# A change to a kernel

A Trainium2 kernel in raw Bass. Each change is traced through the code before it is run; then its result is given, and at the end why.

## The inputs

The reference program's inputs, by name, type and shape:

~~~text
x: float32 [6250, 64]
src: int32 [200000]
dst: int32 [200000]
edge_attr_5: float32 [200000, 5]
L0_gnn_lin_w: float32 [64, 192]
L0_gnn_att_src: float32 [3, 64]
L0_gnn_att_dst: float32 [3, 64]
L0_gnn_lin_edge_w: float32 [5, 192]
L0_gnn_att_edge: float32 [3, 64]
L0_gnn_gat_bias: float32 [192]
L0_gnn_w1: float32 [192, 64]
L0_gnn_b1: float32 [64]
L0_gnn_ln1_g: float32 [64]
L0_gnn_ln1_b: float32 [64]
L0_gnn_w2: float32 [64, 64]
L0_gnn_b2: float32 [64]
L0_gnn_ln2_g: float32 [64]
L0_gnn_ln2_b: float32 [64]
L2_gnn_W1: float32 [128, 64]
L2_gnn_b1: float32 [64]
L2_gnn_W2: float32 [64, 64]
L2_gnn_b2: float32 [64]
L3_gnn_fc_weight: float32 [64, 64]
~~~

## The kernel

This version passes the check below. Parts that the changes do not touch are left out, as marked.

~~~python
from contextlib import ExitStack
import concourse.bass as bass
from concourse import mybir
F32, BF16, I32 = mybir.dt.float32, mybir.dt.bfloat16, mybir.dt.int32
ALU, ACT, AX = mybir.AluOpType, mybir.ActivationFunctionType, mybir.AxisListType
P = 128
N, E, D = 6250, 200000, 64
HEADS, EDIM = 3, 5
SLOPE, EPS = 0.2, 1e-5
BIG = 1e38
STREAMS, PER = 2, 4
U = STREAMS * PER
BUFS = 4
# ... lines 14 to 17 left out
ROWP = 98
ROWT = TILES // ROWP
ROWE = ROWT * P
# ... lines 21 to 25 left out
KEEP, RESET, END, KINDS = 0, 1, 2, 3
# ... lines 27 to 29 left out
TW = D + HEADS + 1
# ... lines 31 to 39 left out
        self.logit = s.sb("logit", [P, TILES, HEADS])
# ... lines 41 to 54 left out
        self.logit = s.sb("logit", [P, NB, WW])
# ... lines 56 to 58 left out
        self.ident = s.sb("ident", [P, P])
def loop_steps(eng, body, skew):
    first = max(1, -(-skew // BUFS))
    for step in range(first * BUFS):
        body(step // BUFS, step % BUFS)
    with eng.Fori(first, LOOPS) as k:
        for j in range(BUFS):
            body(k, j)
    for step in range(CHUNKS, CHUNKS + skew):
        body(step // BUFS, step % BUFS)
def stage(k, j, skew):
    rounds, b = divmod(j - skew, BUFS)
    k = k + rounds if rounds else k
    c = k * BUFS + b
    if isinstance(k, int) and not 0 <= c < CHUNKS:
        return None
    return c, k, b
def upto(c, back=0, layer=0):
    return layer * CHUNKS + c + (BUFS + 1 - back)
# ... lines 78 to 80 left out
def gather_pass(pool, rows, index, table, width, index_ready, rows_in, layer=0):
    def step(k, j):
        c, k, b = stage(k, j, 0)
        pool.wait_ge(index_ready, layer * CHUNKS + c + 1)
        pool.nop(nofuse=True)
# ... lines 86 to 104 left out
def linker(eng, sem):
    count = [0]
    def link(ins):
        count[0] += 1
        ins.then_inc(sem, 1)
# ... lines 110 to 127 left out
def phase_flags(nc, m, d):
    with ExitStack() as ctx:
# ... lines 130 to 132 left out
        flags = s.sb("flags", [ROWP, KINDS, ROWE], BF16)
# ... lines 134 to 138 left out
        def _(sp):
# ... lines 140 to 142 left out
            for kind in range(KINDS):
                sp.wait_ge(flags_ready, kind + 1)
                sp.dma_start(d["flags"][kind, :].rearrange("(p e) -> p e", p=ROWP), flags[:, kind, :]).then_inc(stored, 16)
# ... lines 146 to 164 left out
        def _(dve):
# ... lines 166 to 174 left out
            nc.vector.tensor_scalar(flags[:, KEEP, :], prev[:, :], 0.0, None, ALU.is_equal).then_inc(flags_ready, 1)
            nc.vector.tensor_scalar(flags[:, RESET, :], prev[:, :], -BIG, None, ALU.mult).then_inc(flags_ready, 1)
            nc.vector.tensor_scalar(flags[:, END, :], nxt[:, :], -BIG, None, ALU.mult).then_inc(flags_ready, 1)
def phase_search(nc, m, d):
    with ExitStack() as ctx:
# ... lines 180 to 192 left out
        def _(sp):
            sp.dma_start(firsts[:, :], d["group_first"].unsqueeze(0).broadcast_to([P, GROUPS])).then_inc(loaded, 16)
            sp.dma_start(cross_i[:, :], d["dst_rows"][1 + HALF * P:2 + HALF * P].unsqueeze(0).broadcast_to([P, 1])).then_inc(loaded, 16)
            sp.dma_start(shared16[:, :], d["flags"][KEEP, HALF * P:HALF * P + 1].unsqueeze(0).broadcast_to([P, 1])).then_inc(loaded, 16)
# ... lines 197 to 263 left out
def phase_table(nc, m, d, edge):
    with ExitStack() as ctx:
# ... lines 266 to 285 left out
        def _(sp):
# ... lines 287 to 289 left out
            sp.dma_start(att[:, 0, :], d["att_src"].rearrange("h c -> (h c)").unsqueeze(0).broadcast_to([D, HEADS * D])).then_inc(weights_in, 16)
            sp.dma_start(att[:, 1, :], d["att_dst"].rearrange("h c -> (h c)").unsqueeze(0).broadcast_to([D, HEADS * D])).then_inc(weights_in, 16)
            sp.dma_start(edge_w[:, :, :].rearrange("p a b -> p (a b)"), d["lin_edge_w"].rearrange("h c -> (h c)").unsqueeze(0).broadcast_to([P, EDIM * HEADS * D])).then_inc(weights_in, 16)
            sp.dma_start(att_e[:, :], d["att_edge"].rearrange("h c -> (h c)").unsqueeze(0).broadcast_to([P, HEADS * D])).then_inc(weights_in, 16)
# ... lines 294 to 306 left out
        def _(pe):
            pe.wait_ge(h_ready, 1)
            pe.wait_ge(folded_ready, 1)
            for b in range(NB + 1):
                if b < NB:
                    if b >= 2:
                        pe.wait_ge(taken, b - 1)
                    nc.tensor.transpose(ps_t[:, b % 2, 0:P], m.h[:, b, :], m.ident[:, :]).then_inc(transposed, 1)
# ... lines 315 to 319 left out
        def _(dve):
# ... lines 321 to 323 left out
            for a in range(2):
                link(nc.vector.tensor_tensor(prod[:, :], lin_w[:, :], att[:, a, :], ALU.mult))
                ins = nc.vector.tensor_reduce(out=folded[:, a * HEADS:(a + 1) * HEADS], in_=prod[:, :].rearrange("p (h c) -> p h c", h=HEADS), axis=AX.X, op=ALU.add)
                if a == 0:
                    link(ins)
                else:
                    ins.then_inc(folded_ready, 1)
# ... lines 331 to 346 left out
            nc.vector.tensor_copy(table[:, :, D:D + HEADS], m.logit[:, :, 0:HEADS]).then_inc(table_ready, 1)
def phase_dest(nc, m, d, edge):
    with ExitStack() as ctx:
# ... lines 350 to 357 left out
        logit = s.sb("logit", [P, ROWT, ROWP])
# ... lines 359 to 361 left out
        ps_z = s.ps("ps_z", [ROWP, ROWE])
        ps_w = s.ps("ps_w", [P, ROWT, P])
        value_ready, node_out, scattered, keep_in, loaded, first_in, entry_in = (s.sem(n) for n in ("value_ready", "node_out", "scattered", "keep_in", "loaded", "first_in", "entry_in"))
        logit_ready, logit_t, logit_taken, spread_ready, spread_t, joined = (s.sem(n) for n in ("logit_ready", "logit_t", "logit_taken", "spread_ready", "spread_t", "joined"))
        tail_ready, tail_out, carry_ready, carry_out, sums_ready, stored, gathered, chain = (s.sem(n) for n in ("tail_ready", "tail_out", "carry_ready", "carry_out", "sums_ready", "stored", "gathered", "chain"))
        A = ROWT // PER
        by_row = lambda a, hd: edge.logit[:, :, hd].rearrange("p (k a s i) -> p a i s k", a=A, s=STREAMS, i=PER)[:, a]
        split = lambda t, a: t.rearrange("p (a i) (s k) -> p a i s k", a=A, s=STREAMS)[:, a]
# ... lines 370 to 372 left out
        def _(sp):
            sp.dma_start(first_dst[:, :], d["dst_rows"][1:1 + ROWS].rearrange("(p e) -> p e", p=ROWP)[:, 0:2]).then_inc(first_in, 16)
            sp.dma_start(keep[:, :], d["flags"][KEEP, :].rearrange("(p e) -> p e", p=ROWP)).then_inc(keep_in, 16)
# ... lines 376 to 395 left out
        def _(act):
            for hd in range(HEADS):
                if hd >= 1:
                    act.wait_ge(logit_t, hd)
                for a in range(A):
                    nc.scalar.copy(split(logit[:, :, :], a), by_row(a, hd)).then_inc(logit_ready, 1)
                act.wait_ge(logit_t, hd + 1)
                nc.scalar.copy(logit_r[:, hd, :], ps_z[:, :]).then_inc(logit_taken, 1)
        @block.tensor
        def _(pe):
            for hd in range(HEADS):
                pe.wait_ge(logit_ready, (hd + 1) * A)
                if hd >= 1:
                    pe.wait_ge(logit_taken, hd)
                for t in range(ROWT):
                    last = nc.tensor.transpose(ps_z[:, t * P:(t + 1) * P], logit[:, t, :], m.ident[:, :])
                last.then_inc(logit_t, 1)
            pe.wait_ge(tail_ready, 2)
            pe.wait_ge(logit_taken, HEADS)
            nc.tensor.matmul(ps_z[0:HEADS, 0:ROWP], tail[:, :], m.ident[0:ROWP, 0:ROWP], start=True, stop=True)
            nc.tensor.matmul(ps_z[0:HEADS, P:P + ROWP], whole[:, 0:1].broadcast_to([ROWP, HEADS]), m.ident[0:ROWP, 0:ROWP], start=True, stop=True).then_inc(tail_out, 1)
            pe.wait_ge(carry_ready, 1)
            nc.tensor.matmul(ps_z[:, 512:512 + HEADS], carry_t[:, 0:ROWP], m.ident[0:HEADS, 0:HEADS], start=True, stop=True).then_inc(carry_out, 1)
            for hd in range(HEADS):
# ... lines 420 to 422 left out
                for t in range(ROWT):
                    last = nc.tensor.transpose(ps_w[:, t, 0:ROWP], spread[:, hd % 2, t * P:(t + 1) * P], m.ident[0:ROWP, 0:ROWP])
                last.then_inc(spread_t, 1)
        @block.vector
        def _(dve):
            link = linker(dve, chain)
            link(nc.vector.memset(value[:, :, :], 0.0))
            nc.vector.tensor_copy(value[:, :, 0:HEADS], m.logit[:, :, HEADS:WW]).then_inc(value_ready, 1)
# ... lines 431 to 439 left out
            link(nc.vector.tensor_copy(tail_t[:, :], ps_z[0:HEADS, 0:ROWP]))
            link(nc.vector.tensor_copy(whole_t[:, :], ps_z[0:HEADS, P:P + ROWP]))
            nc.vector.tensor_tensor_scan(carry_t[:, 1:ROWP + 1], whole_t[:, :], tail_t[:, :], 0.0, ALU.mult, ALU.add).then_inc(carry_ready, 1)
            dve.wait_ge(carry_out, 1)
            link(nc.vector.tensor_copy(carry[:, :], ps_z[:, 512:512 + HEADS]))
# ... lines 445 to 456 left out
def phase_gat(nc, m, d, edge):
    with ExitStack() as ctx:
        s = Scope(nc, ctx, "ga")
        SH = STREAMS * HEADS
        rows = s.sb("rows", [P, BUFS, U * TW])
        index = s.sb("index", [P, BUFS, U], I32)
        keep = s.sb("keep", [P, BUFS, PER * P], BF16)
        flags = s.sb("flags", [SH, BUFS, KINDS, PER * P], BF16)
        total = s.sb("total", [P, 2, PER, SH])
        logit = s.sb("logit", [P, BUFS, PER, SH])
        running = s.sb("running", [SH, 2, PER * P])
        top = s.sb("top", [SH, 2, PER * P])
        fall = s.sb("fall", [SH, BUFS, 1])
        factor = s.sb("factor", [SH, BUFS, 1])
        arg = s.sb("arg", [P, 2, PER, SH])
        weight = s.sb("weight", [P, BUFS, PER, SH])
        top_e = s.sb("top_e", [P, BUFS, PER * SH])
        scaled = s.sb("scaled", [P, 2, HEADS, U * D])
        factor_w = s.sb("factor_w", [P, 2, HEADS])
        entry = s.sb("entry", [P, 2, HEADS])
        entry_d = s.sb("entry_d", [SH, 2, 1])
        run = s.sb("run", [P, 2, HEADS, PER * P])
        run_d = s.sb("run_d", [SH, 2, PER * P])
        back = s.sb("back", [P, BUFS, U, SW])
        pick = s.sb("pick", [SH, HEADS, P])
        zeros = s.sb("zeros", [P, U * D])
        ps_z = s.ps("ps_z", [SH, PER * P])
        ps_t = s.ps("ps_t", [P, 512])
        ps_r = s.ps("ps_r", [P, 2, PER * P])
        ps_d = s.ps("ps_d", [SH, PER * P])
        ps_b = s.ps("ps_b", [P, 2, PER * P])
        ps_e = s.ps("ps_e", [P, 512])
        names = ("index_ready", "logit_ready", "logit_t", "running_ready", "top_ready", "fall_ready", "factor_ready", "top_t", "factor_t", "arg_ready", "weight_ready", "top_taken")
        index_ready, logit_ready, logit_t, running_ready, top_ready, fall_ready, factor_ready, top_t, factor_t, arg_ready, weight_ready, top_taken = (s.sem(n) for n in names)
        names = ("scaled_ready", "rows_t", "weight_t", "entry_ready", "run_ready", "run_d_ready", "back_t", "back_d_t", "back_ready", "back_d_ready", "total_ready", "factor_in", "pick_ready", "zeroed", "cleared", "chain")
        scaled_ready, rows_t, weight_t, entry_ready, run_ready, run_d_ready, back_t, back_d_t, back_ready, back_d_ready, total_ready, factor_in, pick_ready, zeroed, cleared, chain = (s.sem(n) for n in names)
        rows_in, keep_in, flags_in, stored = ([s.sem(f"{n}{b}") for b in range(BUFS)] for n in ("rows_in", "keep_in", "flags_in", "stored"))
        last = PER * P - 1
        def items(c, hd, back=0):
            return c * HEADS + (HEADS * BUFS + hd + 1 - back)
        block = ctx.enter_context(nc.Block())
        @block.gpsimd
        def _(pool):
            gather_pass(pool, rows, index, d["table0"], TW, index_ready, rows_in)
        @block.sync
        def _(sp):
            sp.wait_ge(zeroed, 1)
            def step(k, j):
                if now := stage(k, j, 0):
                    c, r, b = now
                    sp.wait_ge(run_d_ready, upto(c, BUFS))
                    sp.nop(nofuse=True)
                    load_flags(sp, keep, d, KEEP, c, b, keep_in)
# ... lines 510 to 522 stand in the diff
        @block.scalar
        def _(act):
            for b in range(BUFS):
                act.sem_inc(stored[b], 16)
            act.sem_inc(factor_ready, BUFS)
            act.sem_inc(weight_ready, BUFS)
            act.sem_inc(back_ready, HEADS * BUFS)
            act.sem_inc(back_d_ready, BUFS)
            def step(k, j):
                if now := stage(k, j, 0):
# ... lines 533 to 549 stand in the diff
                        act.wait_ge(back_t, items(c, hd))
                        nc.scalar.copy(back[:, b, :, hd * D:(hd + 1) * D], ps_b[:, (b * HEADS + hd) % 2, :].rearrange("p (u w) -> p u w", w=D)).then_inc(back_ready, 1)
                    act.wait_ge(top_taken, upto(c))
# ... lines 553 to 559 stand in the diff
                pe.sem_inc(sem, BUFS)
            pe.sem_inc(rows_t, HEADS * BUFS)
# ... lines 562 to 574 stand in the diff
                    pe.wait_ge(top_taken, upto(c, 1))
                    pe.nop(nofuse=True)
                    for i in range(PER):
                        ins = nc.tensor.transpose(ps_t[:, i * SH:(i + 1) * SH], top[:, b % 2, i * P:(i + 1) * P], m.ident[0:SH, 0:SH])
                    ins.then_inc(top_t, 1)
                    pe.wait_ge(factor_ready, upto(c))
# ... lines 581 to 609 stand in the diff
            link = linker(dve, chain)
            nc.vector.memset(zeros[:, :], 0.0).then_inc(zeroed, 1)
            for hd in range(HEADS):
                for st in range(STREAMS):
                    link(nc.vector.tensor_copy(pick[:, hd, st * D:(st + 1) * D], m.ident[0:SH, st * HEADS + hd:st * HEADS + hd + 1].broadcast_to([SH, D])))
            dve.sem_inc(pick_ready, 1)
            link(nc.vector.memset(back[:, :, :, HEADS * D:SW], 0.0))
            link(nc.vector.memset(running[:, 1, last:last + 1], -BIG))
            link(nc.vector.memset(run[:, 1, :, last:last + 1], 0.0))
            link(nc.vector.memset(run_d[:, 1, last:last + 1], 0.0))
            for sem in (logit_ready, running_ready, top_ready, fall_ready, arg_ready, factor_in, top_taken, entry_ready, run_d_ready):
                dve.sem_inc(sem, BUFS)
# ... lines 622 to 641 stand in the diff
                    dve.wait_ge(run_ready, items(c, -1))
                    dve.wait_ge(run_d_ready, upto(c, 1))
                    dve.wait_ge(factor_in, upto(c))
                    nc.vector.tensor_tensor(entry[:, b % 2, :], run[:, (b + 1) % 2, :, last], factor_w[:, b % 2, :], ALU.mult)
                    nc.vector.tensor_tensor(entry_d[:, b % 2, :], run_d[:, (b + 1) % 2, last:last + 1], factor[:, b, :], ALU.mult).then_inc(entry_ready, 1)
                    dve.wait_ge(entry_ready, upto(c))
                    for hd in range(HEADS):
                        dve.wait_ge(rows_t, items(c, hd))
                        dve.wait_ge(back_t, items(c, hd, 2 * HEADS))
                        nc.vector.tensor_tensor_scan(run[:, b % 2, hd, :], keep[:, b, :], ps_r[:, (b * HEADS + hd) % 2, :],
                                                     entry[:, b % 2, hd:hd + 1], ALU.mult, ALU.add).then_inc(run_ready, 1)
                    dve.wait_ge(weight_t, upto(c))
# ... lines 654 to 659 stand in the diff
                    dve.wait_ge(weight_ready, upto(c, 2))
                    nc.vector.tensor_tensor(arg[:, b % 2, :, :], logit[:, b, :, :], ps_t[:, 0:U * HEADS].rearrange("p (i a) -> p i a", i=PER), ALU.subtract).then_inc(arg_ready, 1)
                    dve.wait_ge(entry_ready, upto(c, 2))
                    nc.vector.tensor_copy(factor_w[:, b % 2, :], ps_t[:, U * HEADS:U * HEADS + HEADS]).then_inc(factor_in, 1)
                    dve.wait_ge(back_d_ready, upto(c, BUFS))
                    nc.vector.tensor_copy(top_e[:, b, :], ps_t[:, 0:U * HEADS]).then_inc(top_taken, 1)
                if now := stage(k, j, 0):
                    c, r, b = now
                    dve.wait_ge(rows_in[b], (r + 1) * (16 * U))
                    dve.wait_ge(logit_t, upto(c, BUFS))
                    dve.wait_ge(arg_ready, upto(c, BUFS))
                    for st in range(STREAMS):
                        ins = nc.vector.tensor_tensor(total[:, b % 2, :, st * HEADS:(st + 1) * HEADS],
                                                      rows[:, b, :].rearrange("p (s i w) -> p s i w", s=STREAMS, i=PER)[:, st, :, D:D + HEADS],
                                                      edge.logit[:, bass.ds(c * U + st * PER, PER), :], ALU.add)
# ... lines 675 to 689 stand in the diff
        s = Scope(nc, ctx, "go")
        t = Norm(s)
        sums = s.sb("sums", [P, NB, SW])
        carried = s.sb("carried", [P, SW])
        den = s.sb("den", [P, NB, HEADS])
        mean, own, top = (s.sb(n, [P, NB, HEADS]) for n in ("mean", "own", "top"))
        fall = s.sb("fall", [P, 3, NB, HEADS])
        weighed = s.sb("weighed", [P, NB, HEADS])
        norm = s.sb("norm", [P, NB, HEADS * D])
        y = s.sb("y", [P, NB, D])
        z = s.sb("z", [P, NB, D])
        lin_wt = s.sb("lin_wt", [D, HEADS, D])
        split = s.sb("split", [D, 2, 2 * D])
        w1 = s.sb("w1", [D, HEADS, D])
        w1_01, w1_2 = s.sb("w1_01", [P, D]), s.sb("w1_2", [D, D])
        bias_01, bias_2 = s.sb("bias_01", [P, 1]), s.sb("bias_2", [D, 1])
        fold_01, fold_2 = s.sb("fold_01", [P, D]), s.sb("fold_2", [D, D])
        w2 = s.sb("w2", [D, D])
        vec = s.sb("vec", [P, 6, D])
        bias = s.sb("bias", [P, D])
        left = s.sb("left", [P, 2, P])
        right = s.sb("right", [D, 2, P])
        ps_w = s.ps("ps_w", [P, 3, D])
        ps_l, ps_r = s.ps("ps_l", [P, 2, 512]), s.ps("ps_r", [D, 2, 512])
        ps_y = s.ps("ps_y", [P, 2, 512])
        gathered, loaded, padded, folded, fold_taken = (s.sem(n) for n in ("gathered", "loaded", "padded", "folded", "fold_taken"))
        apart = s.sb("apart", [P, NB])
        fall_ready, factor_ready = s.sem("fall_ready"), s.sem("factor_ready")
        sums_ready, block_t, block_taken, done, drained = (s.sem(n) for n in ("sums_ready", "block_t", "block_taken", "done", "drained"))
        var, std, chain, y_ready = (s.sem(n) for n in ("var", "std", "chain", "y_ready"))
# ... lines 720 to 727 left out
        def _(sp):
# ... lines 729 to 732 left out
            sp.dma_start(bias_01[:, :], d["gat_bias"][0:P].unsqueeze(1)).then_inc(loaded, 16)
            sp.dma_start(bias_2[:, :], d["gat_bias"][P:HEADS * D].unsqueeze(1)).then_inc(loaded, 16)
            sp.dma_start(w2[:, :], d["w2"]).then_inc(loaded, 16)
            sp.dma_start(carried[:, :], d["sums_heads"][ENDROW:ENDROW + 1, :].broadcast_to([P, SW])).then_inc(loaded, 16)
            for i, v in enumerate((d["b1"], d["ln1_g"], d["ln1_b"], d["b2"], d["ln2_g"], d["ln2_b"])):
                sp.dma_start(vec[:, i, :], v.unsqueeze(0).broadcast_to([P, D])).then_inc(loaded, 16)
            sp.wait_ge(loaded, 16 * 14)
        @block.tensor
        def _(pe):
# ... lines 742 to 746 left out
            nc.tensor.matmul(ps_w[:, 2, :], bias_01[:, 0:1].broadcast_to([P, P]), w1_01[:, :], start=True, stop=False)
            nc.tensor.matmul(ps_w[:, 2, :], bias_2[:, 0:1].broadcast_to([D, P]), w1_2[:, :], start=False, stop=True).then_inc(folded, 1)
            pe.wait_ge(fold_taken, 2)
            pe.wait_ge(sums_ready, 1)
            for b in range(NB + 1):
                if b < NB:
                    if b >= 2:
                        pe.wait_ge(block_taken, 2 * (b - 1))
                    nc.tensor.transpose(ps_l[:, b % 2, 0:P], norm[:, b, 0:2 * D], m.ident[:, :])
                    nc.tensor.transpose(ps_r[:, b % 2, 0:P], norm[:, b, 2 * D:HEADS * D], m.ident[:, :]).then_inc(block_t, 1)
# ... lines 757 to 765 left out
            for b in range(NB + 1):
                if b < NB:
                    pe.wait_ge(block_taken, 2 * NB + max(b - 1, 0))
                    nc.tensor.transpose(ps_r[:, b % 2, 0:P], y[:, b, :], m.ident[:, :]).then_inc(block_t, 1)
# ... lines 770 to 777 left out
        def _(act):
            act.wait_ge(fall_ready, 1)
            nc.scalar.activation(fall[:, :, :, :], fall[:, :, :, :], ACT.Exp).then_inc(factor_ready, 1)
            for b in range(NB):
# ... lines 782 to 785 left out
                nc.scalar.copy(right[:, b % 2, :], ps_r[:, b % 2, 0:P]).then_inc(block_taken, 1)
            root(nc, act, t, var, std, 1)
            for b in range(NB):
                act.wait_ge(block_t, NB + b + 1)
                act.wait_ge(done, NB + max(b - 1, 0))
                nc.scalar.copy(right[:, b % 2, :], ps_r[:, b % 2, 0:P]).then_inc(block_taken, 1)
# ... lines 792 to 794 left out
        def _(dve):
# ... lines 796 to 807 left out
            link(nc.vector.tensor_tensor(own[:, :, :], m.logit[:, :, 0:HEADS], mean[:, :, :], ALU.add))
            link(nc.vector.tensor_tensor(own[:, :, :], own[:, :, :], m.logit[:, :, HEADS:WW], ALU.add))
            link(nc.vector.scalar_tensor_tensor(fall[:, 2], own[:, :, :], SLOPE, own[:, :, :], ALU.mult, ALU.max))
            for part, (there, value) in enumerate(((m.join, carried[:, HEADS * D + HEADS:HEADS * D + 2 * HEADS].unsqueeze(1).broadcast_to([P, NB, HEADS])),
                                                   (m.has, sums[:, :, HEADS * D + HEADS:HEADS * D + 2 * HEADS]))):
                link(nc.vector.tensor_scalar(apart[:, :], there[:, :], 1.0, BIG, ALU.subtract, ALU.mult))
                link(nc.vector.tensor_tensor(fall[:, part], bcast(apart[:, :], HEADS), value, ALU.add))
            link(nc.vector.tensor_tensor(top[:, :, :], fall[:, 0], fall[:, 1], ALU.max))
            link(nc.vector.tensor_tensor(top[:, :, :], top[:, :, :], fall[:, 2], ALU.max))
            for part in range(3):
                link(nc.vector.tensor_tensor(fall[:, part], fall[:, part], top[:, :, :], ALU.subtract))
            dve.sem_inc(fall_ready, 1)
            dve.wait_ge(factor_ready, 1)
            link(nc.vector.tensor_tensor(den[:, :, :], fall[:, 0], carried[:, HEADS * D:HEADS * D + HEADS].unsqueeze(1).broadcast_to([P, NB, HEADS]), ALU.mult))
            link(nc.vector.tensor_tensor(weighed[:, :, :], fall[:, 1], sums[:, :, HEADS * D:HEADS * D + HEADS], ALU.mult))
            link(nc.vector.tensor_tensor(den[:, :, :], den[:, :, :], weighed[:, :, :], ALU.add))
            link(nc.vector.tensor_tensor(den[:, :, :], den[:, :, :], fall[:, 2], ALU.add))
            link(nc.vector.reciprocal(den[:, :, :], den[:, :, :]))
            for part in range(3):
                link(nc.vector.tensor_tensor(fall[:, part], fall[:, part], den[:, :, :], ALU.mult))
            for hd in range(HEADS):
                part, out = sums_h[:, :, hd, :], norm[:, :, hd * D:(hd + 1) * D]
                link(nc.vector.tensor_tensor(part, part, bcast(fall[:, 1, :, hd], D), ALU.mult))
                link(nc.vector.tensor_tensor(z[:, :, :], bcast(fall[:, 0, :, hd], D), carried[:, hd * D:(hd + 1) * D].unsqueeze(1).broadcast_to([P, NB, D]), ALU.mult))
                link(nc.vector.tensor_tensor(part, part, z[:, :, :], ALU.add))
                link(nc.vector.tensor_tensor(z[:, :, :], m.h[:, :, :], bcast(fall[:, 2, :, hd], D), ALU.mult))
                ins = nc.vector.tensor_tensor(out, part, z[:, :, :], ALU.add)
                if hd < HEADS - 1:
                    link(ins)
                else:
                    ins.then_inc(sums_ready, 1)
# ... lines 839 to 865 left out
def scatter_starts(nc, pool, m, d, rows, scattered):
    for b in range(NB):
        pool.indirect_dma_start(d["filled"], bass.IndirectOffsetOnAxis(m.start_row[:, b:b + 1], 0), rows[:, b, :], None).then_inc(scattered, 16)
def repeat_start(nc, sp, m, d, scattered, border_out):
    sp.wait_ge(scattered, 16 * NB)
    sp.nop(nofuse=True)
# ... lines 872 to 874 left out
def load_flags(sp, flags, d, kinds, c, b, flags_in):
    for st in range(STREAMS):
        sp.dma_start(flags[st * D:(st + 1) * D, b], flags_row(d["flags"], kinds, c, st, D)).then_inc(flags_in[b], 16)
def to_channels(nc, out, rows, ident):
    for i in range(PER):
        last = nc.tensor.transpose(out[:, i * P:(i + 1) * P], rows[:, i * P:(i + 1) * P], ident)
    return last
def slot(u):
    return u % PER * STREAMS + u // PER
def gather_rows(pool, rows, index, table, index_ready, rows_in, layer=0):
    def step(k, j):
        c, k, b = stage(k, j, 0)
        pool.wait_ge(index_ready, layer * CHUNKS + c + 1)
        pool.nop(nofuse=True)
# ... lines 889 to 892 left out
def phase_light(nc, m, d):
    with ExitStack() as ctx:
        s = Scope(nc, ctx, "li")
        rows = s.sb("rows", [P, BUFS, U * D])
        index = s.sb("index", [P, BUFS, U], I32)
        keep = s.sb("keep", [P, BUFS, PER * P], BF16)
        run = s.sb("run", [P, 2, PER * P])
# ... lines 900 to 903 left out
        ps_r = s.ps("ps_r", [P, 2, PER * P])
        ps_b = s.ps("ps_b", [P, 2, PER * P])
        index_ready, rows_t, run_ready, back_t, back_ready = (s.sem(n) for n in ("index_ready", "rows_t", "run_ready", "back_t", "back_ready"))
# ... lines 907 to 918 left out
        def _(sp):
            sp.dma_start(d["table"].rearrange("(p b) w -> p b w", b=NB), m.h[:, :, :]).then_inc(table_out, 16)
            with sp.Fori(0, LAYERS) as n:
                def step(k, j):
                    if now := stage(k, j, 0):
                        c, r, b = now
                        sp.wait_ge(run_ready, upto(c, BUFS, n))
                        sp.nop(nofuse=True)
                        load_flags(sp, keep, d, 0, c, b, keep_in)
                    if now := stage(k, j, 3):
                        c, r, b = now
                        sp.wait_ge(back_ready, upto(c, 0, n))
# ... lines 931 to 937 left out
                sp.dma_start(carried[:, :], d["sums"][ENDROW:ENDROW + 1, :].broadcast_to([P, D])).then_inc(carried_in, 16)
# ... lines 939 to 942 left out
        def _(act):
            act.sem_inc(back_ready, BUFS)
            for b in range(BUFS):
                act.sem_inc(stored[b], 16)
            with act.Fori(0, LAYERS) as n:
                def step(k, j):
                    if now := stage(k, j, 0):
                        c, r, b = now
                        act.wait_ge(rows_t, upto(c, BUFS, n))
                        nc.scalar.copy(index[:, b, :], m.src[:, bass.ds(c * U, U)]).then_inc(index_ready, 1)
                    if now := stage(k, j, 2):
                        c, r, b = now
                        act.wait_ge(back_t, upto(c, 0, n))
                        act.wait_ge(stored[b], n * (16 * LOOPS) + (r + 1) * 16)
                        nc.scalar.copy(back[:, b, :], ps_b[:, b % 2, :]).then_inc(back_ready, 1)
                loop_steps(act, step, 2)
        @block.tensor
        def _(pe):
            pe.sem_inc(rows_t, BUFS)
            pe.sem_inc(back_t, BUFS)
            with pe.Fori(0, LAYERS) as n:
                def step(k, j):
                    if now := stage(k, j, 0):
                        c, r, b = now
                        pe.wait_ge(rows_in[b], n * (16 * U * LOOPS) + (r + 1) * (16 * U))
                        pe.wait_ge(run_ready, upto(c, 2, n))
                        to_channels(nc, ps_r[:, b % 2, :], rows[:, b, :], m.ident[:, :]).then_inc(rows_t, 1)
                    if now := stage(k, j, 1):
                        c, r, b = now
                        pe.wait_ge(run_ready, upto(c, 0, n))
                        pe.wait_ge(back_ready, upto(c, 2, n))
                        to_channels(nc, ps_b[:, b % 2, :], run[:, b % 2, :], m.ident[:, :]).then_inc(back_t, 1)
                loop_steps(pe, step, 1)
        @block.vector
        def _(dve):
            dve.sem_inc(run_ready, BUFS)
            with dve.Fori(0, LAYERS) as n:
                nc.vector.memset(run[:, 1, PER * P - 1:PER * P], 0.0).then_inc(chain, 1)
                dve.wait_ge(chain, n * 3 + 1)
                def step(k, j):
                    c, r, b = stage(k, j, 0)
                    dve.wait_ge(rows_t, upto(c, 0, n))
                    dve.wait_ge(keep_in[b], n * (16 * STREAMS * LOOPS) + (r + 1) * (16 * STREAMS))
                    dve.wait_ge(back_t, upto(c, 2, n))
                    dve.wait_ge(run_ready, upto(c, 1, n))
                    nc.vector.tensor_tensor_scan(run[:, b % 2, :], keep[:, b, :], ps_r[:, b % 2, :],
                                                 run[:, (b + 1) % 2, PER * P - 1:PER * P], ALU.mult, ALU.add).then_inc(run_ready, 1)
# ... lines 990 to 992 left out
                join_sum(nc, lambda ins, i: (ins.then_inc(chain, 1), dve.wait_ge(chain, n * 3 + (i + 2))), m, node, carried, wide[:, :, :])
# ... lines 994 to 999 left out
def phase_edge_tables(nc, m, d):
    with ExitStack() as ctx:
# ... lines 1002 to 1015 left out
        def _(sp):
            sp.dma_start(w[:, :, :], d["w1e"].rearrange("(a i) o -> i a o", a=2)).then_inc(loaded, 16)
            sp.dma_start(b1[:, :], d["b1e"].unsqueeze(0).broadcast_to([P, D])).then_inc(loaded, 16)
# ... lines 1019 to 1036 left out
        def _(pe):
            pe.wait_ge(h_ready, 1)
            pe.wait_ge(w_ready, 1)
            for b in range(NB + 1):
                if b < NB:
                    if b >= 2:
                        pe.wait_ge(taken, b - 1)
                    nc.tensor.transpose(ps_t[:, b % 2, 0:P], m.h[:, b, :], m.ident[:, :]).then_inc(transposed, 1)
# ... lines 1045 to 1052 left out
        def _(dve):
            link = linker(dve, chain)
            dve.wait_ge(loaded, 32)
            nc.vector.tensor_tensor(w[:, 0, :], w[:, 0, :], w[:, 1, :], ALU.subtract).then_inc(w_ready, 1)
# ... lines 1057 to 1064 left out
class Pass:
    def __init__(self, s):
        self.rows = s.sb("rows", [P, BUFS, U * D])
        self.index = s.sb("index", [P, BUFS, U], I32)
        self.fill = s.sb("fill", [P, BUFS, U * D])
        self.flags = s.sb("flags", [P, BUFS, 2, PER * P], BF16)
        self.dest = s.sb("dest", [P, 2, PER * P])
        self.run = s.sb("run", [P, 2, PER * P])
        self.back = s.sb("back", [P, BUFS, U * D])
        self.ps_r, self.ps_f, self.ps_m, self.ps_b = (s.ps(n, [P, 2, PER * P]) for n in ("ps_r", "ps_f", "ps_m", "ps_b"))
        self.rows_in, self.fill_in, self.flags_in, self.stored = ([s.sem(f"{n}{b}") for b in range(BUFS)] for n in ("rows_in", "fill_in", "flags_in", "stored"))
        self.index_ready, self.both_t, self.dest_ready, self.run_ready = (s.sem(n) for n in ("index_ready", "both_t", "dest_ready", "run_ready"))
        self.back_t, self.back_ready, self.message = (s.sem(n) for n in ("back_t", "back_ready", "message"))
def pass_sync(sp, d, w):
    def step(k, j):
        if now := stage(k, j, 0):
# ... lines 1081 to 1084 left out
            sp.wait_ge(w.run_ready, upto(c, BUFS))
# ... lines 1086 to 1095 left out
def pass_scalar(nc, act, m, w, middle):
# ... lines 1097 to 1099 left out
    def step(k, j):
# ... lines 1101 to 1112 left out
def pass_tensor(nc, pe, m, w, free, middle):
# ... lines 1114 to 1116 left out
    def step(k, j):
# ... lines 1118 to 1140 left out
def phase_edge_max(nc, m, d):
    with ExitStack() as ctx:
# ... lines 1143 to 1177 left out
        def _(dve):
# ... lines 1179 to 1184 left out
            def step(k, j):
# ... lines 1186 to 1238 left out
def phase_dot(nc, m, d):
    with ExitStack() as ctx:
# ... lines 1241 to 1244 left out
        scaled = s.sb("scaled", [P, 2, PER * P])
        ones = s.sb("ones", [P, P])
        source_ready, prod_ready, scaled_ready, ones_ready, chain = (s.sem(n) for n in ("source_ready", "prod_ready", "scaled_ready", "ones_ready", "chain"))
# ... lines 1248 to 1275 left out
        def _(dve):
# ... lines 1277 to 1286 left out
            def step(k, j):
# ... lines 1288 to 1422 left out
~~~

## The check

Each version is built for the chip and then run in the instruction-level simulator with its race detector on. The run must end, and the outputs must be finite and agree with the reference within bounds. A version can fail by a data race, a semaphore race, a deadlock, NaN or inf, wrong values, a read of memory that it has not written, or a refusal by the build. The simulator fills memory that was never written with NaN and refuses most reads of bytes that still belong to an earlier tile.

## Change 1, to the kernel above

~~~diff
--- before.py
+++ after.py
@@ -510,13 +510,13 @@
                     for st in range(STREAMS):
                         sp.dma_start(flags[st * HEADS:(st + 1) * HEADS, b], flags_row(d["flags"], slice(0, KINDS), c, st, HEADS)).then_inc(flags_in[b], 16)
                     sp.dma_start(d["filled"][bass.ds(c * (P * U), P * U), :].rearrange("(p u) w -> p (u w)", u=U), zeros[:, :]).then_inc(cleared, 16)
-                if now := stage(k, j, 6):
+                if now := stage(k, j, 5):
                     c, r, b = now
                     sp.wait_ge(back_d_ready, upto(c))
                     sp.nop(nofuse=True)
                     sp.dma_start(d["sums_heads"][bass.ds(c * (P * U), P * U), :].rearrange("(p u) w -> p (u w)", u=U),
                                  back[:, b].rearrange("p u w -> p (u w)")).then_inc(stored[b], 16)
-            loop_steps(sp, step, 6)
+            loop_steps(sp, step, 5)
             for b in range(BUFS):
                 sp.wait_ge(stored[b], 16 * (LOOPS + 1))
             sp.wait_ge(cleared, 16 * CHUNKS)
@@ -533,17 +533,7 @@
                     c, r, b = now
                     act.wait_ge(scaled_ready, items(c, HEADS - 1, HEADS * BUFS))
                     nc.scalar.copy(index[:, b, :], m.src[:, bass.ds(c * U, U)]).then_inc(index_ready, 1)
-                if now := stage(k, j, 1):
-                    c, r, b = now
-                    act.wait_ge(fall_ready, upto(c))
-                    act.wait_ge(entry_ready, upto(c, BUFS))
-                    nc.scalar.activation(factor[:, b, :], fall[:, b, :], ACT.Exp).then_inc(factor_ready, 1)
-                if now := stage(k, j, 2):
-                    c, r, b = now
-                    act.wait_ge(arg_ready, upto(c))
-                    act.wait_ge(weight_t, upto(c, BUFS))
-                    nc.scalar.activation(weight[:, b, :, :], arg[:, b % 2, :, :], ACT.Exp).then_inc(weight_ready, 1)
-                if now := stage(k, j, 5):
+                if now := stage(k, j, 4):
                     c, r, b = now
                     act.wait_ge(stored[b], (r + 1) * 16)
                     for hd in range(HEADS):
@@ -553,7 +543,17 @@
                     nc.scalar.copy(back[:, b, :, HEADS * D + HEADS:HEADS * D + 2 * HEADS], top_e[:, b, :].rearrange("p (u w) -> p u w", w=HEADS))
                     act.wait_ge(back_d_t, upto(c))
                     nc.scalar.copy(back[:, b, :, HEADS * D:HEADS * D + HEADS], ps_e[:, 0:U * HEADS].rearrange("p (u w) -> p u w", w=HEADS)).then_inc(back_d_ready, 1)
-            loop_steps(act, step, 5)
+                if now := stage(k, j, 1):
+                    c, r, b = now
+                    act.wait_ge(fall_ready, upto(c))
+                    act.wait_ge(entry_ready, upto(c, BUFS))
+                    nc.scalar.activation(factor[:, b, :], fall[:, b, :], ACT.Exp).then_inc(factor_ready, 1)
+                if now := stage(k, j, 2):
+                    c, r, b = now
+                    act.wait_ge(arg_ready, upto(c))
+                    act.wait_ge(weight_t, upto(c, BUFS))
+                    nc.scalar.activation(weight[:, b, :, :], arg[:, b % 2, :, :], ACT.Exp).then_inc(weight_ready, 1)
+            loop_steps(act, step, 4)
         @block.tensor
         def _(pe):
             for sem in (logit_t, top_t, factor_t, weight_t, back_d_t):
@@ -562,13 +562,29 @@
             pe.sem_inc(back_t, HEADS * BUFS)
             pe.wait_ge(pick_ready, 1)
             def step(k, j):
-                if now := stage(k, j, 0):
-                    c, r, b = now
-                    pe.wait_ge(logit_ready, upto(c))
-                    pe.wait_ge(running_ready, upto(c, 1))
+                if now := stage(k, j, 3):
+                    c, r, b = now
+                    for hd in range(HEADS):
+                        pe.wait_ge(scaled_ready, items(c, hd))
+                        pe.wait_ge(run_ready, items(c, hd, 2))
+                        to_channels(nc, ps_r[:, (b * HEADS + hd) % 2, :], scaled[:, b % 2, hd, :], m.ident[:, :]).then_inc(rows_t, 1)
+                    pe.wait_ge(weight_ready, upto(c))
+                    pe.wait_ge(run_d_ready, upto(c, 1))
                     for i in range(PER):
-                        ins = nc.tensor.transpose(ps_z[:, i * P:(i + 1) * P], logit[:, b, i, :], m.ident[:, :])
-                    ins.then_inc(logit_t, 1)
+                        ins = nc.tensor.transpose(ps_d[:, i * P:(i + 1) * P], weight[:, b, i, :], m.ident[:, :])
+                    ins.then_inc(weight_t, 1)
+                if now := stage(k, j, 4):
+                    c, r, b = now
+                    for hd in range(HEADS):
+                        pe.wait_ge(run_ready, items(c, hd))
+                        pe.wait_ge(back_ready, items(c, hd, 2))
+                        to_channels(nc, ps_b[:, (b * HEADS + hd) % 2, :], run[:, b % 2, hd, :], m.ident[:, :]).then_inc(back_t, 1)
+                    pe.wait_ge(run_d_ready, upto(c))
+                    pe.wait_ge(back_d_ready, upto(c, 1))
+                    pe.nop(nofuse=True)
+                    for i in range(PER):
+                        ins = nc.tensor.transpose(ps_e[:, i * SH:(i + 1) * SH], run_d[:, b % 2, i * P:(i + 1) * P], m.ident[0:SH, 0:SH])
+                    ins.then_inc(back_d_t, 1)
                 if now := stage(k, j, 1):
                     c, r, b = now
                     pe.wait_ge(top_ready, upto(c))
@@ -581,29 +597,13 @@
                     for hd in range(HEADS):
                         ins = nc.tensor.matmul(ps_t[:, U * HEADS + hd:U * HEADS + hd + 1], pick[:, hd, :], factor[:, b, :], start=True, stop=True)
                     ins.then_inc(factor_t, 1)
-                if now := stage(k, j, 3):
-                    c, r, b = now
-                    for hd in range(HEADS):
-                        pe.wait_ge(scaled_ready, items(c, hd))
-                        pe.wait_ge(run_ready, items(c, hd, 2))
-                        to_channels(nc, ps_r[:, (b * HEADS + hd) % 2, :], scaled[:, b % 2, hd, :], m.ident[:, :]).then_inc(rows_t, 1)
-                    pe.wait_ge(weight_ready, upto(c))
-                    pe.wait_ge(run_d_ready, upto(c, 1))
+                if now := stage(k, j, 0):
+                    c, r, b = now
+                    pe.wait_ge(logit_ready, upto(c))
+                    pe.wait_ge(running_ready, upto(c, 1))
                     for i in range(PER):
-                        ins = nc.tensor.transpose(ps_d[:, i * P:(i + 1) * P], weight[:, b, i, :], m.ident[:, :])
-                    ins.then_inc(weight_t, 1)
-                if now := stage(k, j, 4):
-                    c, r, b = now
-                    for hd in range(HEADS):
-                        pe.wait_ge(run_ready, items(c, hd))
-                        pe.wait_ge(back_ready, items(c, hd, 2))
-                        to_channels(nc, ps_b[:, (b * HEADS + hd) % 2, :], run[:, b % 2, hd, :], m.ident[:, :]).then_inc(back_t, 1)
-                    pe.wait_ge(run_d_ready, upto(c))
-                    pe.wait_ge(back_d_ready, upto(c, 1))
-                    pe.nop(nofuse=True)
-                    for i in range(PER):
-                        ins = nc.tensor.transpose(ps_e[:, i * SH:(i + 1) * SH], run_d[:, b % 2, i * P:(i + 1) * P], m.ident[0:SH, 0:SH])
-                    ins.then_inc(back_d_t, 1)
+                        ins = nc.tensor.transpose(ps_z[:, i * P:(i + 1) * P], logit[:, b, i, :], m.ident[:, :])
+                    ins.then_inc(logit_t, 1)
             loop_steps(pe, step, 4)
         @block.vector
         def _(dve):
@@ -622,20 +622,15 @@
             dve.sem_inc(scaled_ready, HEADS * BUFS)
             dve.sem_inc(run_ready, HEADS * BUFS)
             def step(k, j):
-                if now := stage(k, j, 1):
-                    c, r, b = now
-                    dve.wait_ge(logit_t, upto(c))
-                    dve.wait_ge(flags_in[b], (r + 1) * (16 * STREAMS))
-                    dve.wait_ge(running_ready, upto(c, 1))
-                    nc.vector.tensor_tensor_scan(running[:, b % 2, :], flags[:, b, RESET, :], ps_z[:, :],
-                                                 running[:, (b + 1) % 2, last:last + 1], ALU.add, ALU.max).then_inc(running_ready, 1)
-                    dve.wait_ge(running_ready, upto(c))
-                    dve.wait_ge(top_t, upto(c, 2))
-                    nc.vector.tensor_tensor_scan(top[:, b % 2, ::-1], flags[:, b, END, ::-1], running[:, b % 2, ::-1],
-                                                 -BIG, ALU.add, ALU.max).then_inc(top_ready, 1)
-                    dve.wait_ge(top_ready, upto(c))
-                    dve.wait_ge(factor_ready, upto(c, BUFS))
-                    nc.vector.tensor_scalar(fall[:, b, :], running[:, (b + 1) % 2, last:last + 1], top[:, b % 2, 0:1], 0.0, ALU.subtract, ALU.min).then_inc(fall_ready, 1)
+                if now := stage(k, j, 3):
+                    c, r, b = now
+                    dve.wait_ge(weight_ready, upto(c))
+                    for hd in range(HEADS):
+                        dve.wait_ge(rows_t, items(c, hd, 2 * HEADS))
+                        nc.vector.tensor_tensor(scaled[:, b % 2, hd, :].rearrange("p (i s w) -> p i s w", i=PER, s=STREAMS),
+                                                rows[:, b, :].rearrange("p (s i w) -> p i s w", s=STREAMS, i=PER)[:, :, :, 0:D],
+                                                weight[:, b, :, :].rearrange("p i (s a) -> p i s a", s=STREAMS)[:, :, :, hd].unsqueeze(3).broadcast_to([P, PER, STREAMS, D]),
+                                                ALU.mult).then_inc(scaled_ready, 1)
                 if now := stage(k, j, 4):
                     c, r, b = now
                     dve.wait_ge(keep_in[b], (r + 1) * (16 * STREAMS))
@@ -654,6 +649,20 @@
                     dve.wait_ge(back_d_t, upto(c, 2))
                     nc.vector.tensor_tensor_scan(run_d[:, b % 2, :], flags[:, b, KEEP, :], ps_d[:, :],
                                                  entry_d[:, b % 2, :], ALU.mult, ALU.add).then_inc(run_d_ready, 1)
+                if now := stage(k, j, 1):
+                    c, r, b = now
+                    dve.wait_ge(logit_t, upto(c))
+                    dve.wait_ge(flags_in[b], (r + 1) * (16 * STREAMS))
+                    dve.wait_ge(running_ready, upto(c, 1))
+                    nc.vector.tensor_tensor_scan(running[:, b % 2, :], flags[:, b, RESET, :], ps_z[:, :],
+                                                 running[:, (b + 1) % 2, last:last + 1], ALU.add, ALU.max).then_inc(running_ready, 1)
+                    dve.wait_ge(running_ready, upto(c))
+                    dve.wait_ge(top_t, upto(c, 2))
+                    nc.vector.tensor_tensor_scan(top[:, b % 2, ::-1], flags[:, b, END, ::-1], running[:, b % 2, ::-1],
+                                                 -BIG, ALU.add, ALU.max).then_inc(top_ready, 1)
+                    dve.wait_ge(top_ready, upto(c))
+                    dve.wait_ge(factor_ready, upto(c, BUFS))
+                    nc.vector.tensor_scalar(fall[:, b, :], running[:, (b + 1) % 2, last:last + 1], top[:, b % 2, 0:1], 0.0, ALU.subtract, ALU.min).then_inc(fall_ready, 1)
                 if now := stage(k, j, 2):
                     c, r, b = now
                     dve.wait_ge(factor_t, upto(c))
@@ -675,15 +684,6 @@
                     ins.then_inc(total_ready, 1)
                     dve.wait_ge(total_ready, c + 1)
                     nc.vector.scalar_tensor_tensor(logit[:, b, :, :], total[:, b % 2, :, :], SLOPE, total[:, b % 2, :, :], ALU.mult, ALU.max).then_inc(logit_ready, 1)
-                if now := stage(k, j, 3):
-                    c, r, b = now
-                    dve.wait_ge(weight_ready, upto(c))
-                    for hd in range(HEADS):
-                        dve.wait_ge(rows_t, items(c, hd, 2 * HEADS))
-                        nc.vector.tensor_tensor(scaled[:, b % 2, hd, :].rearrange("p (i s w) -> p i s w", i=PER, s=STREAMS),
-                                                rows[:, b, :].rearrange("p (s i w) -> p i s w", s=STREAMS, i=PER)[:, :, :, 0:D],
-                                                weight[:, b, :, :].rearrange("p i (s a) -> p i s a", s=STREAMS)[:, :, :, hd].unsqueeze(3).broadcast_to([P, PER, STREAMS, D]),
-                                                ALU.mult).then_inc(scaled_ready, 1)
             loop_steps(dve, step, 4)
 def phase_gat_out(nc, m, d):
     with ExitStack() as ctx:
~~~

### Trace

1. The hunks in order:
- Sync: the store of `back` moves from skew 6 to 5, and so does `loop_steps`; `stored[b]` and `back_d_ready` are touched.
- Scalar: the `back` stage moves from skew 5 to 4 and is placed before the `factor` and `weight` stages; `loop_steps` goes from 5 to 4.
- Tensor: stage order 0,1,3,4 becomes 3,4,1,0; `ps_r`, `ps_d`, `ps_b`, `ps_e`, `ps_t`, `ps_z` are touched.
- Vector: order 1,4,2,0,3 becomes 3,4,1,2,0; `scaled`, `run`, `running`, `arg`, `logit` are touched.

No shape, slot count or wait value changes.

2. Loop bounds. Scalar: `first = max(1, -(-4 // 4))` = 1, so the prologue is steps 0-3 and the loop starts at k=1. There `stage(1, 0, 4)` gives rounds −1, b=0, c=0, and steps 0-3 return None. The tail `range(CHUNKS, CHUNKS + 4)` gives c = CHUNKS−4 to CHUNKS−1. Sync: skew 5 gives first=2. Step 5 is in the prologue and stores c=0; at k=2, j=0, `divmod(-5, 4)` is (−2, 3), so c=3. The tail of 5 ends at CHUNKS−1. Every chunk is visited once, with no negative index.

3. Deadlock? Take step t, each stage s working on chunk t−s.
- Vector S3 needs `weight_ready` of t−3 (scalar, step t−1) and `rows_t` of t−5 (tensor, t−2).
- Vector S4 needs `rows_t` and `weight_t` of t−4 (tensor, t−1), `factor_in` of t−4 (vector, t−2), and `back_t`/`back_d_t` of t−6 (tensor, t−2).
- Tensor S3 needs `scaled_ready` of t−3 (vector S3, same step), `run_ready` two items back, for hd=0 chunk t−4 hd=1, and `run_d_ready` of t−4. All come from vector S3/S4 of step t, which need tensor only through t−1.

No cycle so far.

4. Tensor S4 and scalar S4 now share step t. Tensor waits `back_ready, items(c, hd, 2)`: hd=0 and 1 need chunk t−5, hd=2 needs this chunk's hd=0. Scalar copies hd=0 after `back_t` of hd=0, so the two alternate. Tensor's `back_d_ready, upto(c, 1)` is t−5, from scalar at t−1. Scalar needs `top_taken` of t−4 (vector, t−2) and `stored` of t−8, issued by sync at t−3. It finishes.

5. Does scalar S4 standing before S1 starve anyone? Tensor S1 waits `factor_ready` of t−1, from scalar S1 in step t, after scalar S4. Scalar S4 needs tensor S4, which the new tensor order places before S1. Vector S1 supplies `fall_ready` using `logit_t` of t−1 from tensor S0 at t−1. Tensor S1's `top_taken` of t−2 comes from vector S2, which needs `factor_t` of t−2 (tensor, t−1), `weight_ready` of t−4 and `back_d_ready` of t−6. Scalar S2 then gets `arg_ready` of t−2.

6. Last stages: vector S0 needs the gather of t, started by scalar S0 after `scaled_ready` of t−4 (vector, t−1). Tensor S0 needs `logit_ready` of t and `running_ready` of t−1, both vector step t. Sync S0 waits `run_d_ready` of t−4, vector step t; chunk t−1's flags needed only t−5. No cycle.

7. SBUF reuse after reordering, where same-engine order might have been relied on:
- `weight` slot: scalar waits `weight_t, upto(c, BUFS)`; tensor increments that after waiting all three `scaled_ready`, so vector's reads are covered too.
- `factor`: `entry_ready` of c−4 follows `factor_in`, hence `factor_t`.
- `scaled`: `rows_t, items(c, hd, 2 * HEADS)`. `run`/`run_d`: `back_t`/`back_d_t` two chunks back.
- `factor_w`: `entry_ready, upto(c, 2)`; `arg`: `weight_ready` c−2; `top`: `top_t` c−2; `top_e`: `back_d_ready` c−4.
- `logit`: `logit_t` and `arg_ready` c−4. `rows`: the index waits on `scaled_ready`.

Each closes by a semaphore. Vector read-after-write also keeps explicit waits: `running_ready`, `top_ready`, `entry_ready`, `run_d_ready`, `total_ready`.

8. PSUM: the Trainium skill says two engines in one bank and quadrant collide. The six tensors take 1+1+2+1+2+1 = 8 banks. `ps_z` is guarded by `running_ready` c−1, `ps_t` by `top_taken` c−1, `ps_r` by `run_ready` n−2, `ps_d` by `run_d_ready` c−1, `ps_b` by `back_ready` n−2, `ps_e` by `back_d_ready` c−1. No accumulation group spans a stage, so moving stages clears no partial sum.

9. Semaphores: could two stores share `stored[b]` in flight? Store c+4 needs `back_d_ready` of c+4, which follows scalar's wait `(r + 1) * 16` for store c. The initial 16 makes r=0 pass, and sync's final `16 * (LOOPS + 1)` matches. `keep_in` and `flags_in` reload only after `run_d_ready` of c, past both waits.

10. Weighing: no fault found. The riskiest new access is the scalar write of `back[:, b]` one step earlier, against the store; `act.wait_ge(stored[b], (r + 1) * 16)` closes it, and the store side is held by `back_d_ready`. The forecast is a pass.

Verdict before the run: it passes the check (chance of passing: 92 in 100).

### Result

The version deadlocked.

~~~text
DeadlockException: Deadlock detected!
simulate(): machine quiescent with 14 timeline(s) still parked — deadlock:
  Core 0: DVE waits for ACT, ACT waits for PE, PE waits for DVE.
  The program has branches, so an instruction said to be still to come may never run.
  Core 0: DVE is stuck at I-9570 (FusedRegOps, just before kernel.py:630): ga_weight_ready (Sem110) is 6 and must be >= 7. ACT I-2158 (Activation, kernel.py:555) would add 1, but comes 13 instructions after I-2130, where ACT is stuck; 5 more instructions would add to it.
  Core 0: ACT is stuck at I-2130 (TensorCopy, kernel.py:541): ga_back_t (Sem118) is 12 and must be >= 13. PE I-2496 (Matmult, kernel.py:880) would add 1, but comes 15 instructions after I-2471, where PE is stuck; 23 more instructions would add to it.
  Core 0: PE is stuck at I-2471 (Matmult, kernel.py:880): ga_run_ready (Sem116) is 15 and must be >= 16. DVE I-3145 (TensorScalarPtr, kernel.py:646) adds 1 on each pass of its loop, an
~~~

## Trying a fix

`upto(2)` is 7: DVE stands at the scaling stage of chunk 2, step 5. `items(0, 0)` is 13: ACT stands at the `back` stage of chunk 0, step 4, before its `weight` stage for chunk 2. `items(1, 2, 2)` is 16: PE stands at `rows_t` of chunk 1, head 2, also step 4. It needs chunk 1's head 0 in `run`, which DVE scans in step 5, after the scaling. Step 3 of the trace worked out head 0 only. PE's `back_t` follows that stage, so the ring closes. The change set it off by putting `back` in ACT's step 4, ahead of `weight`, with DVE's scaling ahead of its scans. A repair must free `weight_ready` from that step's `back_t`. Restoring DVE's order would also do; moving ACT's block keeps both deep-first orders and every new skew.

~~~diff
--- before.py
+++ after.py
@@ -534,4 +534,14 @@
                     act.wait_ge(scaled_ready, items(c, HEADS - 1, HEADS * BUFS))
                     nc.scalar.copy(index[:, b, :], m.src[:, bass.ds(c * U, U)]).then_inc(index_ready, 1)
+                if now := stage(k, j, 1):
+                    c, r, b = now
+                    act.wait_ge(fall_ready, upto(c))
+                    act.wait_ge(entry_ready, upto(c, BUFS))
+                    nc.scalar.activation(factor[:, b, :], fall[:, b, :], ACT.Exp).then_inc(factor_ready, 1)
+                if now := stage(k, j, 2):
+                    c, r, b = now
+                    act.wait_ge(arg_ready, upto(c))
+                    act.wait_ge(weight_t, upto(c, BUFS))
+                    nc.scalar.activation(weight[:, b, :, :], arg[:, b % 2, :, :], ACT.Exp).then_inc(weight_ready, 1)
                 if now := stage(k, j, 4):
                     c, r, b = now
@@ -544,14 +554,4 @@
                     act.wait_ge(back_d_t, upto(c))
                     nc.scalar.copy(back[:, b, :, HEADS * D:HEADS * D + HEADS], ps_e[:, 0:U * HEADS].rearrange("p (u w) -> p u w", w=HEADS)).then_inc(back_d_ready, 1)
-                if now := stage(k, j, 1):
-                    c, r, b = now
-                    act.wait_ge(fall_ready, upto(c))
-                    act.wait_ge(entry_ready, upto(c, BUFS))
-                    nc.scalar.activation(factor[:, b, :], fall[:, b, :], ACT.Exp).then_inc(factor_ready, 1)
-                if now := stage(k, j, 2):
-                    c, r, b = now
-                    act.wait_ge(arg_ready, upto(c))
-                    act.wait_ge(weight_t, upto(c, BUFS))
-                    nc.scalar.activation(weight[:, b, :, :], arg[:, b % 2, :, :], ACT.Exp).then_inc(weight_ready, 1)
             loop_steps(act, step, 4)
         @block.tensor
~~~

ACT's exponentials in step t need DVE only through step t and PE only through step t-1, so DVE can scale and scan in step t+1. That frees PE's third head, then its `back_t`, then ACT's copies. PE's `factor_ready` comes before those copies and cannot close a new ring. No count or slot changes. The remaining risk is a race or a second ring that the deadlock hid; each reuse still has its wait, so a pass is likely. Chance of passing: 90 in 100.

The patched version passed the check.

The run confirms that moving ACT's two exponential stages ahead of `back` removes the deadlock; the patched version was not run on a chip. The patch cures the fault and gives up only ACT's `back`-first order. "A repair must free `weight_ready`" is false: moving DVE's scans ahead of its scaling also breaks the ring. "Restoring DVE's order" in full would not do: its first stage waits for `logit_t`, now behind PE's blocked stage. Neither was run.

## Why change 1 failed

The deciding rule comes from the code: each engine takes its printed waits in order, so a wait whose producer stands behind another wait inherits that wait too. `ps_r` has two slots for three heads, so the third head's slot is freed only by the scan of its own chunk's first head.

Before the change, ACT ran `weight` ahead of `back`, whose PE transposes came from PE's stage 4 of the step before, and DVE ran stage 4 before stage 3.

A chip would hang too; the Trainium skill's hang-debugging page names unsatisfiable semaphore waits as a cause (not run).

The trace in hindsight. Step 3 went wrong. It recorded "`run_ready` two items back, for hd=0 chunk t−4 hd=1" and never evaluated hd=2, which gives chunk t−3, head 0, produced by DVE at step t+1. Its claim that everything comes "from vector S3/S4 of step t" is therefore false.

Step 4 noticed the same arithmetic for `back_ready`, yet concluded "It finishes" without asking whether PE could reach stage 4 past stage 3. Step 5 likewise compared PE's stage 4 only with stage 1. Step 3's "No cycle so far" rests on its false claim, and step 6's "No cycle" is false for the same reason. Step 10's "no fault found" rests on these.

Substituting hd=2 in `pe.wait_ge(run_ready, items(c, hd, 2))` and following what stands ahead of DVE's scan and of ACT's `weight` stage would have shown the loop. The patched version leaves that wait as it is.

To carry over. When stages of a software pipeline are reordered across engines, evaluate each back-offset wait for every inner index, including the last head. One that reaches into its own chunk may depend on the other engine's next step, so follow what stands ahead of that producer.
